# A change to a kernel

A Trainium2 kernel in raw Bass. Each change is traced through the code before it is run; then its result is given, and at the end why.

## The kernel

This version passes the check below. Parts that the changes do not touch are left out, as marked.

~~~python
from contextlib import ExitStack
import concourse.bass as bass
from concourse import mybir
F32 = mybir.dt.float32
F32R = mybir.dt.float32r
BF16 = mybir.dt.bfloat16
I32 = mybir.dt.int32
ALU = mybir.AluOpType
ACT = mybir.ActivationFunctionType
AX = mybir.AxisListType
HEADS = 16
DK = 8
EPS = 1e-5
HI = 64
LK = 78
# ... lines 16 to 18 left out
def flamingo(nc, x, ctx_in, g_xattn, g_ffn, Wq, bq, Wk, bk, Wv, bv, Wo, bo, Wg, bg, W1, b1, W2, b2, out):
    B, T, D = x.shape
    KV, DC = ctx_in.shape[1:]
    CB = 4
    QUADS = B // CB
    XB = 8
    LOADS = B // XB
    HALF = HEADS // 2
    RK = KV - HI
    RR = HALF * RK
    CH = 4
    PAIR = 2 * DK
    CT = 2 * PAIR
    SCALE = float(1.0 / (DK ** 0.5))
    E, _, F = W1.shape
    FC = F // 128
    TILE = 256
    SUB = TILE // 128
    TILES = 2 * B * T // TILE + E
# ... lines 38 to 43 stand in the diff
    O_W2 = F + FC
    O_B2 = O_W2 + FC * D
    BUNDLE = O_B2 + D
# ... lines 47 to 53 stand in the diff
        def ps(name, shape, dt=F32):
            return es.enter_context(nc.psum_tensor(name, shape, dt))
        def sem(name):
            return es.enter_context(nc.semaphore(name))
        ident = sb("ident", [128, 128])
# ... lines 59 to 66 left out
        gate = sb("gate", [128, 2])
# ... lines 68 to 97 left out
        rank_e = sb("rank_e", [T, E])
        ones = sb("ones", [T, T], BF16)
        before = sb("before", [T, T], BF16)
# ... lines 101 to 105 left out
        top = sb("top", [T, B, 2])
        onehot = sb("onehot", [T, XB, 2, E])
        chosen = sb("chosen", [T, XB + 1, E], BF16)
        weight = sb("weight", [T, B, 2])
        row_stat = sb("row_stat", [T, B])
        base = sb("base", [T, E])
        region = sb("region", [T, E])
        place = sb("place", [T, XB, E])
        slot_f = sb("slot_f", [T, XB, 2])
        labels = sb("labels", [T, XB, 2, 2], I32)
# ... lines 116 to 140 stand in the diff
                size *= d
            view = space[:, start:start + size]
            if len(dims) == 2:
                return view.rearrange("p (a b) -> p a b", b=dims[1])
# ... lines 145 to 157 stand in the diff
        xgT = late_keys[:, 4 * F:4 * F + 2 * TILE].rearrange("p (u s) -> p u s", u=2)
        xgT_low = late_keys[:, 4 * F + 2 * TILE:4 * F + 4 * TILE].rearrange("p (u s) -> p u s", u=2)
        s_ps = ps("s_ps", [T, 4, 512])
        pair_ps = ps("pair_ps", [128, 2, 512])
        av_ps = ps("av_ps", [T, 512])
# ... lines 163 to 168 stand in the diff
        kv_weights_in = sem("kv_weights_in")
# ... lines 170 to 188 left out
        turn_sb = sem("turn_sb")
# ... lines 190 to 192 left out
        s_done = sem("s_done")
        max_done = sem("max_done")
        less_done = sem("less_done")
        exp_done = sem("exp_done")
        ptA_ps = sem("ptA_ps")
        ptB_ps = sem("ptB_ps")
        ptA_sb = sem("ptA_sb")
        ptB_sb = sem("ptB_sb")
        av_done = sem("av_done")
# ... lines 202 to 204 left out
        cc_done = sem("cc_done")
        xbo_done = sem("xbo_done")
        x2_done = sem("x2_done")
        logit_done = sem("logit_done")
# ... lines 209 to 216 left out
        chain = sem("chain")
        pool_passed = sem("pool_passed")
# ... lines 219 to 223 left out
        route = sem("route")
# ... lines 225 to 230 stand in the diff
        scattered = [sem(f"scattered{u}") for u in range(ROWS_DEEP)]
        xg_in = [sem(f"xg_in{u}") for u in range(2)]
# ... lines 233 to 236 left out
        xgT_ps = sem("xgT_ps")
        xgT_high = sem("xgT_high")
        xgT_sb = sem("xgT_sb")
        h_ps = sem("h_ps")
# ... lines 241 to 247 stand in the diff
        res_chain = sem("res_chain")
        res_done = sem("res_done")
# ... lines 250 to 257 stand in the diff
        KM_IN = 16 * HEADS
        def steps(eng, step):
            for k in range(FIRST, START * XB):
                step(k, k % XB, k // XB)
# ... lines 262 to 268 stand in the diff
        def has_turn(k):
            return has(k, 0) or has(k, 3) or has(k, 5)
        def group(u, turn):
            return turn - 1 if u >= 5 else turn - 2
# ... lines 273 to 280 left out
        def quad(k, u, turn):
            late_half = u // CB
            return turn * 2 + (1 + late_half), turn + late_half, u % CB
        def has_quad(k):
            return not isinstance(k, int) or 0 <= k // CB + 1 < QUADS
# ... lines 286 to 299 stand in the diff
        def _(sp):
            def load_ctx(c, u):
                if c >= 2:
                    sp.wait_ge(ctxT_ps, c - 1)
                src = ctx_in[c * CB:(c + 1) * CB]
                sp.dma_start(ctx_rows[:, u, :, 0:DC], src.rearrange("b p d -> p b d")).then_inc(ctx_rows_in[u], 16)
# ... lines 306 to 337 left out
            for c in range(QUADS):
# ... lines 339 to 341 left out
                    load_ctx(c + 2, c % 2)
# ... lines 343 to 375 stand in the diff
                sp.dma_start(picked[:, u], expert_out[bass.ds(c * (RB * T * 2), RB * T * 2), :].rearrange(
# ... lines 377 to 383 left out
        def _(pool):
            made = [0]
            def make(instruction):
                made[0] += 1
                instruction.then_inc(const_made, 1)
                pool.wait_ge(const_made, made[0])
# ... lines 390 to 397 left out
            def routing_consts(k):
                if k == 0:
                    make(nc.gpsimd.memset(ones[:, :], 1.0))
                    make(nc.gpsimd.affine_select(out=before[:, :], in_=ones[:, :], compare_op=ALU.is_gt, fill=0.0,
                                                 base=0, pattern=[[1, T]], channel_multiplier=-1))
# ... lines 403 to 416 stand in the diff
                    make(nc.gpsimd.memset(empty[:, :, :, :], 0.0))
                if k == 3:
                    make(nc.gpsimd.iota(empty[:, :, :, D].bitcast(I32), pattern=[[TILE, 2], [1, SUB]],
                                        base=2 * B * T, channel_multiplier=SUB))
            def step(k, u, turn):
                if has_norm(k):
                    pool.wait_ge(var_done, k + 2)
                    if isinstance(k, int) and k == -1:
                        pool.wait_ge(masks_made, 4)
                    nc.gpsimd.sem_inc(pool_passed)
# ... lines 427 to 450 left out
                if has(k, 21):
# ... lines 452 to 455 left out
                    nc.gpsimd.sem_inc(pool_passed)
                    for c in range(2):
                        nc.gpsimd.indirect_dma_start(
                            out=routed, out_offset=bass.IndirectOffsetOnAxis(
                                ap=nrow[:, d, c, D + 1:D + 2].bitcast(I32), axis=0),
                            in_=nrow[:, d, c, 0:D + 1], in_offset=None).then_inc(scattered[d], 16)
# ... lines 462 to 477 stand in the diff
            act.dma_start(wk[DC:DC + 1, :], bk.rearrange("(a n) -> a n", a=1)).then_inc(kv_weights_in, 16)
# ... lines 479 to 483 left out
            act.dma_start(gate[:, 0:1], g_xattn.partition_broadcast(128)).then_inc(gates_done, 16)
            act.dma_start(gate[:, 1:2], g_ffn.partition_broadcast(128)).then_inc(gates_done, 16)
# ... lines 486 to 572 left out
            def tile_step(k, u):
                if has_tile(k, 0):
                    act.wait_ge(xgT_ps, k + 1)
                    if has_tile(k, 2):
                        act.wait_ge(h_ps, k - 1)
                    nc.scalar.activation(xgT[:, u, :], misc_ps[:, 0:TILE], ACT.Copy).then_inc(xgT_high, 1)
                if has_tile(k, 1):
                    v = 1 - u
                    act.wait_ge(h_ps, k)
                    act.wait_ge(w2_done, k)
                    if has_tile(k, 3):
                        act.wait_ge(y_ps, k - 2)
# ... lines 585 to 591 stand in the diff
                              xs[:, bass.ds(i * RB, RB), :]).then_inc(res_out, 16)
            act.wait_ge(res_out, 16 * (B // RB))
        @block.vector
        def _(dve):
# ... lines 596 to 608 left out
            nc.vector.tensor_copy(
                v_rest[:, :, :, :, :].rearrange("p u b x (c s d) -> p (u b x) c s d", s=2, d=PAIR)[:, :, :, 1],
                restmask[:, :].rearrange("p (c d) -> p c d", d=PAIR).unsqueeze(1).broadcast_to(
                    [RR, 2 * CB * 2, CH, PAIR])).then_inc(masks_made, 1)
# ... lines 613 to 618 stand in the diff
                    dve.wait_ge(s_done, 2 * b + (x + 1))
                    at(dve, less_done, 2 * b + (x - 1))
                    nc.vector.tensor_reduce(
                        mx[:, x, :],
                        s_ps[:, 2 * x:2 * x + 2, 0:CH * LK].rearrange("q t (r k) -> q t r k", k=LK)[:, :, :, 0:KV],
                        AX.X, ALU.max).then_inc(max_done, 1)
# ... lines 625 to 682 left out
                def routing_end(g):
# ... lines 684 to 704 left out
                    if u == 3:
                        dve.wait_ge(route, first + 21)
                        nc.vector.tensor_reduce(slot_f[:, :, :], onehot[:, :, :, :], AX.X, ALU.add).then_inc(route, 1)
                    if u == 4:
# ... lines 709 to 711 left out
                        nc.vector.tensor_copy(labels[:, :, :, 0], result_row[:, bass.ds(g * XB, XB), :]).then_inc(route, 1)
                def places(g):
# ... lines 714 to 723 stand in the diff
                if has(k, 2):
# ... lines 725 to 817 left out
                if has(k, 20):
                    g, j, d, uses = row_of(u, turn, 20)
# ... lines 820 to 825 stand in the diff
                    low = w1_low[:, e * F:(e + 1) * F]
                    nc.vector.tensor_tensor(low.bitcast(F32R), low, experts[:, e, 0:F], ALU.subtract).then_inc(w1_split, 1)
                if has_quad(k):
                    c, _, phase = quad(k, u, turn)
                    if phase == 0:
                        dve.wait_ge(ctxT_sb, c + 1)
                        at(dve, v_rest_ps, c)
                        rows = ctxT[:, :].rearrange("p (b k) -> p b k", b=CB)
                        nc.vector.tensor_copy(
                            ctx_pairs[:, :, :].rearrange("p b (i k) -> p b i k", i=2),
                            rows[:, :, 0:HI].unsqueeze(2).broadcast_to([DC + 1, CB, 2, HI])).then_inc(copies_done, 1)
# ... lines 837 to 925 stand in the diff
                    dve.wait_ge(picked_in[u], i * 16 + 16)
# ... lines 927 to 936 left out
        def _(pe):
# ... lines 938 to 944 left out
            def quad_read(k, u, turn):
# ... lines 946 to 950 left out
                if phase == 2:
                    pe.wait_ge(v_even_done, c + 1)
# ... lines 953 to 958 stand in the diff
# ... lines 959 to 961 left out
                    pe.wait_ge(km_in[half], (turn if u == 0 else turn + 1) * KM_IN)
# ... lines 963 to 965 left out
                    for n, (qpart, kpart) in enumerate(((0, 0), (1, 0), (0, 1))):
                        for t in range(4):
                            rows = slice(32 * t, 32 * t + 32)
                            last = nc.tensor.matmul(s_ps[:, t, 0:CH * LK], qst[rows, v, qpart, :],
                                                    km[rows, half, kpart, j].rearrange("p r k -> p (r k)"),
# ... lines 971 to 982 stand in the diff
# ... lines 983 to 1016 left out
                if has_quad(k):
# ... lines 1018 to 1041 left out
                    if phase == 3:
# ... lines 1043 to 1047 left out
                        last.then_inc(v_rest_ps, 1)
                if has(k, 1):
# ... lines 1050 to 1056 stand in the diff
                if has_turn(k):
                    if has(k, 2):
                        pe.wait_ge(ptB_sb, 2 * k - 2)
# ... lines 1060 to 1073 left out
                if has_turn(k):
                    if has_quad(k):
                        quad_read(k, u, turn)
# ... lines 1077 to 1082 stand in the diff
                        last = nc.tensor.matmul(misc_ps[:, 0:T], wq[:, :], tT[:, 0:T], start=True, stop=True)
                    if has(k, 3):
                        last = nc.tensor.matmul(misc_ps[:, T:2 * T], tT[:, T:2 * T], wo[:, :], start=True, stop=True)
                    if has(k, 5):
                        if isinstance(k, int) and k == 5:
# ... lines 1088 to 1093 stand in the diff
                if has(k, 2):
# ... lines 1095 to 1097 left out
                    last.then_inc(back_ps, 1)
# ... lines 1099 to 1103 left out
            def tile_step(k, u):
                if has_tile(k, 0):
                    pe.wait_ge(xg_in[u], (k // 2) * 16 + 16 if isinstance(k, int) else (k - u) * 8 + 16)
# ... lines 1107 to 1112 stand in the diff
                    pe.wait_ge(xgT_sb, k)
                    pe.wait_ge(w1_done, 2 * k)
                    if has_tile(k, 3):
                        pe.wait_ge(h_sb, (k - 2) * FC)
                    for c in range(FC):
                        dst = st_ps[:, v, c // 2, (c % 2) * TILE:(c % 2 + 1) * TILE]
                        high = w1_now[:, v, c * 128:(c + 1) * 128]
                        low = w1_low_now[:, v, c * 128:(c + 1) * 128]
                        nc.tensor.matmul(dst, high, xgT[:, v, :], start=True, stop=False)
                        nc.tensor.matmul(dst, low, xgT[:, v, :], start=False, stop=False)
                        last = nc.tensor.matmul(dst, high, xgT_low[:, v, :], start=False, stop=True)
                    last.then_inc(h_ps, 1)
                if has_tile(k, 2):
                    pe.wait_ge(h_sb, (k - 1) * FC)
                    pe.wait_ge(w2_done, k - 1)
                    if has_tile(k, 4):
                        pe.wait_ge(y_done, k - 3)
                    for s_ in range(SUB):
                        for c in range(FC):
                            last = nc.tensor.matmul(pair_ps[:, u, s_ * D:(s_ + 1) * D],
                                                    hT[:, u, c, s_ * 128:(s_ + 1) * 128],
# ... lines 1134 to 1141 stand in the diff
def kernel(**inputs):
# ... lines 1143 to 1156 left out
~~~

## The check

Each version is built for the chip and then run in the instruction-level simulator with its race detector on. The run must end, and the outputs must be finite and agree with the reference within bounds. A version can fail by a data race, a semaphore race, a deadlock, NaN or inf, wrong values, a read of memory that it has not written, or a refusal by the build. The simulator fills memory that was never written with NaN and refuses most reads of bytes that still belong to an earlier tile. The race detector takes semaphore waits and drains, with what follows from them, as order. Queue order serves between TensorE's matmuls and transposes, except in the row-tile case below; on another engine it does not order a compute instruction's write after an earlier compute instruction's read, whatever the distance. It also counts as data races, when nothing orders them, two engines on one PSUM bank and 32-partition quadrant, reads included; two matmuls from different row tiles of one tiling mode into one bank and quadrant; and two Pool instructions in which different Q7 cores both read or both write the same 16 partitions, the cores being counted from each operand's start partition. A wait on an engine's compute instruction covers its earlier compute instructions. Most reads of SBUF or PSUM bytes last written under another tensor's name are refused, padding included.

## Change 1, to the kernel above

~~~diff
--- before.py
+++ after.py
@@ -38,6 +38,9 @@
     ROWS_DEEP = 8
     REGION = B * T + TILE
     ROUTE = 26
+    Y_DEEP = 8
+    EARLY = 40
+    EARLY_GROUPS = 6
     RB = 4
     PICKS = 4
     O_B1 = F
@@ -47,7 +50,7 @@
     NORMS = B + 8
     es = ExitStack()
     with es:
-        routed = nc.dram_tensor("routed", (E * REGION + 2 * TILE, D + 1), F32, kind="Internal").ap()
+        routed = nc.dram_tensor("routed", (E * REGION + TILE, D + 1), F32, kind="Internal").ap()
         expert_out = nc.dram_tensor("expert_out", (2 * B * T + 2 * TILE, D), F32, kind="Internal").ap()
         def sb(name, shape, dt=F32):
             return es.enter_context(nc.sbuf_tensor(name, shape, dt))
@@ -116,25 +119,27 @@
         scale_now = sb("scale_now", [T, XB])
         shift_now = sb("shift_now", [T, XB])
         nrow = sb("nrow", [T, ROWS_DEEP, 2, D + 2])
-        ntile = sb("ntile", [T, E])
-        ntile_i = sb("ntile_i", [T, E], I32)
-        cum = sb("cum", [T, 2, E])
-        first_row = sb("first_row", [T, E])
-        row_step = sb("row_step", [1, E - 1])
+        tiles_f = sb("tiles_f", [T, E])
+        tiles_i = sb("tiles_i", [T, E], I32)
+        whole = sb("whole", [T, E])
+        up_to = sb("up_to", [T, E, E])
+        up_to_tiles = sb("up_to_tiles", [T, E, E])
+        cum = sb("cum", [T, 2 * E])
+        rest_first = sb("rest_first", [T, E])
+        first_row = sb("first_row", [T, 2 * E + 1])
+        row_step = sb("row_step", [T, 2 * E])
+        expert_step = sb("expert_step", [T, 2 * E])
+        reached = sb("reached", [T, 2 * E])
+        reached_by = sb("reached_by", [T, 2 * E])
+        tile_no = sb("tile_no", [T, 1])
+        tile_rows = sb("tile_rows", [T, 1])
+        tile_f = sb("tile_f", [T, 2])
+        tile_table = sb("tile_table", [1, 2, 2, TILES], I32)
         fill_row = sb("fill_row", [1, E], I32)
-        tile_no = sb("tile_no", [1, TILES])
-        spare = sb("spare", [1, TILES])
-        reached = sb("reached", [1, TILES, E])
-        row_steps = sb("row_steps", [1, TILES, E - 1])
-        row_f = sb("row_f", [1, TILES])
-        spare_by = sb("spare_by", [1, TILES])
-        tile_f = sb("tile_f", [1, TILES])
-        tile_row = sb("tile_row", [1, TILES], I32)
-        tile_expert = sb("tile_expert", [1, TILES], I32)
         empty = sb("empty", [128, 2, SUB, D + 1])
         result_row = sb("result_row", [T, B, 2], I32)
         row_first = sb("row_first", [128, 2, SUB], I32)
-        row_now = sb("row_now", [128, 2, SUB], I32)
+        row_now = sb("row_now", [128, Y_DEEP, SUB], I32)
         def part(space, start, *dims):
             size = 1
             for d in dims:
@@ -145,13 +150,13 @@
             return view.rearrange("p (a b c) -> p a b c", b=dims[1], c=dims[2])
         O_XG = max(2 * BUNDLE + 2 * FC * TILE, PICKS * RB * 2 * D)
         O_YB = O_XG + 2 * SUB * (D + 1)
-        late = sb("late", [128, O_YB + 2 * SUB * D])
+        late = sb("late", [128, O_YB + Y_DEEP * SUB * D])
         v_pairs = late[:, 0:2 * CB * HALF * CT].rearrange("p (u b j c) -> p u b j c", u=2, b=CB, j=HALF)
         wbuf = part(late, 0, 2, BUNDLE)
         hT = part(late, 2 * BUNDLE, 2, FC, TILE)
         picked = part(late, 0, PICKS, RB, 2 * D)
         xg = part(late, O_XG, 2, SUB, D + 1)
-        yb = part(late, O_YB, 2, SUB, D)
+        yb = part(late, O_YB, Y_DEEP, SUB, D)
         late_keys = km[:, :, :, :, :, :].rearrange("p u t b r k -> p (u t b r k)")
         w1_now = late_keys[:, 0:2 * F].rearrange("p (u f) -> p u f", u=2)
         w1_low_now = late_keys[:, 2 * F:4 * F].rearrange("p (u f) -> p u f", u=2)
@@ -163,6 +168,8 @@
         misc_ps = ps("misc_ps", [128, 512])
         turned_rows = pair_ps[:, 1, T:4 * T]
         count_ps = s_ps[:, 2, CH * LK + 8:CH * LK + 8 + (XB + 1) * E]
+        last_count_ps = av_ps[:, 0:(XB + 1) * E]
+        table_ps = [misc_ps[0:1, 2 * T + 16:2 * T + 16 + 2 * TILES], av_ps[0:1, T:T + 2 * TILES]]
         st_ps = s_ps[:, :, :].rearrange("p (v c) n -> p v c n", v=2)
         const_made = sem("const_made")
         masks_made = sem("masks_made")
@@ -225,6 +232,7 @@
         count_done = sem("count_done")
         fill_known = sem("fill_known")
         filled = sem("filled")
+        tile_columns = sem("tile_columns")
         table_done = sem("table_done")
         row_x = sem("row_x")
         row_label = sem("row_label")
@@ -241,7 +249,7 @@
         h_sb = sem("h_sb")
         y_ps = sem("y_ps")
         y_done = sem("y_done")
-        y_out = [sem(f"y_out{u}") for u in range(2)]
+        y_out = [sem(f"y_out{u}") for u in range(Y_DEEP)]
         row_first_done = sem("row_first_done")
         row_now_done = sem("row_now_done")
         picked_in = [sem(f"picked_in{u}") for u in range(PICKS)]
@@ -250,8 +258,9 @@
         res_out = sem("res_out")
         block = es.enter_context(nc.Block())
         FIRST = -CB
-        LAST_STEP = B + 21
-        ALL_CONSTS = 15
+        LATE = B + 5
+        LATE_STEPS = 16
+        ALL_CONSTS = 19
         SPLIT = 16
         START = 4
         TURNS = B // XB - 1 - START
@@ -262,7 +271,7 @@
             with eng.Fori(0, TURNS) as i:
                 for u in range(XB):
                     step(i * XB + (START * XB + u), u, i + START)
-            for k in range(B - XB, LAST_STEP):
+            for k in range(B - XB, LATE):
                 step(k, k % XB, k // XB)
         def has(k, lag):
             return not isinstance(k, int) or 0 <= k - lag < B
@@ -286,14 +295,15 @@
         def half_of(u, lag):
             b = (u - lag) % XB
             return (b // CB) % 2, b % CB
-        def tile_steps(eng, step):
-            for k in range(4):
-                step(k, k % 2)
-            with eng.Fori(0, (TILES - 4) // 2) as i:
-                for u in range(2):
-                    step(i * 2 + (4 + u), u)
-            for k in range(TILES, TILES + 2):
-                step(k, k % 2)
+        def tile_steps(eng, step, tile_step, body):
+            for t in range(LATE_STEPS):
+                step(LATE + t, (LATE + t) % XB, (LATE + t) // XB)
+                tile_step(t, t % body)
+            with eng.Fori(0, (TILES - LATE_STEPS) // body) as i:
+                for u in range(body):
+                    tile_step(i * body + (LATE_STEPS + u), u)
+            for t in range(TILES, TILES + 2):
+                tile_step(t, t % body)
         def has_tile(k, lag):
             return not isinstance(k, int) or 0 <= k - lag < TILES
         @block.sync
@@ -343,33 +353,38 @@
                 mask_keys(c, c % 2)
                 if c in (2, 3, 5, 7):
                     load_experts((2, 3, 5, 7).index(c))
+            def load_tile(table, i, u):
+                idx = tile_table[0:1, table, 0, i:i + 1] if isinstance(i, int) else tile_table[0:1, table, 0, bass.ds(i, 1)]
+                row = sp.value_load(idx, min_val=0, max_val=E * REGION)
+                if not isinstance(i, int) or i >= 2:
+                    sp.wait_ge(xgT_ps, i - 1)
+                    sp.wait_ge(row_first_done, i - 1)
+                sp.dma_start(xg[:, u], routed[bass.ds(row, TILE), :].rearrange("(p s) d -> p s d", s=SUB)).then_inc(xg_in[u], 16)
             sp.wait_ge(const_made, ALL_CONSTS)
-            for u in range(2):
-                sp.dma_start(routed[E * REGION + u * TILE:E * REGION + (u + 1) * TILE, :].rearrange(
-                    "(p s) d -> p s d", s=SUB), empty[:, u]).then_inc(filled, 16)
+            sp.dma_start(routed[E * REGION:E * REGION + TILE, :].rearrange("(p s) d -> p s d", s=SUB),
+                         empty[:, 0]).then_inc(filled, 16)
+            sp.wait_ge(table_done, 1)
+            for u in range(ROWS_DEEP):
+                sp.wait_ge(scattered[u], 32 * EARLY_GROUPS)
+            for i in range(LATE_STEPS):
+                load_tile(0, i, i % 2)
             sp.wait_ge(fill_known, 1)
             for e in range(E):
                 row = sp.value_load(fill_row[0:1, e:e + 1], min_val=0, max_val=E * REGION - TILE)
                 sp.dma_start(routed[bass.ds(row, TILE), :].rearrange("(p s) d -> p s d", s=SUB),
                              empty[:, e % 2]).then_inc(filled, 16)
-            sp.wait_ge(filled, 16 * (E + 2))
-            sp.wait_ge(table_done, 1)
+            with sp.Fori(0, (EARLY - LATE_STEPS) // 2) as i:
+                for u in range(2):
+                    load_tile(0, i * 2 + (u + LATE_STEPS), u)
+            sp.wait_ge(filled, 16 * (E + 1))
+            sp.wait_ge(table_done, 2)
             for u in range(ROWS_DEEP):
                 sp.wait_ge(scattered[u], 32 * (B // ROWS_DEEP))
-            def load_tile(i, u):
-                row = sp.value_load(tile_row[0:1, i:i + 1] if isinstance(i, int) else tile_row[0:1, bass.ds(i, 1)],
-                                    min_val=0, max_val=E * REGION + TILE)
-                if not isinstance(i, int):
-                    sp.wait_ge(xgT_ps, i - 1)
-                    sp.wait_ge(row_first_done, i - 1)
-                sp.dma_start(xg[:, u], routed[bass.ds(row, TILE), :].rearrange("(p s) d -> p s d", s=SUB)).then_inc(xg_in[u], 16)
-            for u in range(2):
-                load_tile(u, u)
-            with sp.Fori(0, TILES // 2 - 1) as i:
+            with sp.Fori(0, (TILES - EARLY) // 2) as i:
                 for u in range(2):
-                    load_tile(i * 2 + (u + 2), u)
-            for u in range(2):
-                sp.wait_ge(y_out[u], 16 * SUB * (TILES // 2))
+                    load_tile(1, i * 2 + (u + EARLY), u)
+            for u in range(Y_DEEP):
+                sp.wait_ge(y_out[u], 16 * SUB * (TILES // Y_DEEP))
             def load_picked(c, u):
                 if not isinstance(c, int):
                     sp.wait_ge(res_done, (c - (PICKS - 1)) * RB)
@@ -403,14 +418,19 @@
                 if k == 1:
                     make(nc.gpsimd.iota(rank_e[:, :], pattern=[[-1, E]], base=E, channel_multiplier=0,
                                         allow_small_or_imprecise_dtypes=True))
-                    make(nc.gpsimd.iota(tile_no[:, :], pattern=[[1, TILES]], base=0, channel_multiplier=0,
+                    make(nc.gpsimd.iota(tile_no[:, :], pattern=[[0, 1]], base=0, channel_multiplier=1,
                                         allow_small_or_imprecise_dtypes=True))
+                    make(nc.gpsimd.iota(tile_rows[:, :], pattern=[[0, 1]], base=0, channel_multiplier=TILE,
+                                        allow_small_or_imprecise_dtypes=True))
+                    make(nc.gpsimd.iota(first_row[:, 2 * E:2 * E + 1], pattern=[[0, 1]], base=E * REGION,
+                                        channel_multiplier=-TILE, allow_small_or_imprecise_dtypes=True))
+                    make(nc.gpsimd.memset(expert_step[:, :], 1.0))
+                    make(nc.gpsimd.memset(expert_step[:, E - 1:E], 1.0 - E))
+                    make(nc.gpsimd.memset(expert_step[:, 2 * E - 1:2 * E], 0.0))
                     make(nc.gpsimd.iota(base[:, :], pattern=[[REGION, E]], base=0, channel_multiplier=0,
                                         allow_small_or_imprecise_dtypes=True))
                     make(nc.gpsimd.iota(region[:, :], pattern=[[REGION, E]], base=0, channel_multiplier=0,
                                         allow_small_or_imprecise_dtypes=True))
-                    make(nc.gpsimd.iota(spare[:, :], pattern=[[0, TILES // 2], [TILE, 2]], base=E * REGION,
-                                        channel_multiplier=0, allow_small_or_imprecise_dtypes=True))
                 if k == 2:
                     make(nc.gpsimd.iota(result_row[:, :, :], pattern=[[2 * T, B], [1, 2]], base=0,
                                         channel_multiplier=2))
@@ -462,16 +482,23 @@
                 if isinstance(k, int):
                     routing_consts(k)
             steps(pool, step)
-            with pool.Fori(0, TILES // 2) as i:
-                for u in range(2):
-                    k = i * 2 + u
-                    pool.wait_ge(row_now_done, k + 1)
-                    pool.wait_ge(y_done, k + 1)
-                    nc.gpsimd.sem_inc(pool_passed)
-                    for s_ in range(SUB):
-                        nc.gpsimd.indirect_dma_start(
-                            out=expert_out, out_offset=bass.IndirectOffsetOnAxis(ap=row_now[:, u, s_:s_ + 1], axis=0),
-                            in_=yb[:, u, s_, :], in_offset=None).then_inc(y_out[u], 16)
+            def results(k, u):
+                pool.wait_ge(row_now_done, k + 1)
+                pool.wait_ge(y_done, k + 1)
+                nc.gpsimd.sem_inc(pool_passed)
+                for s_ in range(SUB):
+                    nc.gpsimd.indirect_dma_start(
+                        out=expert_out, out_offset=bass.IndirectOffsetOnAxis(ap=row_now[:, u, s_:s_ + 1], axis=0),
+                        in_=yb[:, u, s_, :], in_offset=None).then_inc(y_out[u], 16)
+            for t in range(LATE_STEPS):
+                step(LATE + t, (LATE + t) % XB, (LATE + t) // XB)
+                if t >= 3:
+                    results(t - 3, (t - 3) % Y_DEEP)
+            for t in range(LATE_STEPS - 3, LATE_STEPS):
+                results(t, t % Y_DEEP)
+            with pool.Fori(0, (TILES - LATE_STEPS) // Y_DEEP) as i:
+                for u in range(Y_DEEP):
+                    results(i * Y_DEEP + (LATE_STEPS + u), u)
         @block.scalar
         def _(act):
             act.dma_start(wk[0:DC, :], Wk).then_inc(kv_weights_in, 16)
@@ -585,7 +612,8 @@
                     for c in range(FC):
                         nc.scalar.activation(hT[:, v, c, :], st_ps[:, v, c // 2, (c % 2) * TILE:(c % 2 + 1) * TILE],
                                              ACT.Gelu_apprx_tanh, bias=wbuf[:, v, O_B1 + c:O_B1 + c + 1]).then_inc(h_sb, 1)
-            tile_steps(act, tile_step)
+            act.wait_ge(s_done, 2 * B)
+            tile_steps(act, step, tile_step, 2)
             with act.Fori(0, B // RB) as i:
                 act.wait_ge(res_done, i * RB + RB)
                 act.dma_start(out[bass.ds(i * RB, RB)].rearrange("b p d -> p b d"),
@@ -613,6 +641,47 @@
             for half in range(2):
                 nc.vector.memset(km[:, half, :, :, :, :].bitcast(F32), 0.0).then_inc(masks_made, 1)
             nc.vector.memset(chosen[:, XB, :], 0.0).then_inc(masks_made, 1)
+            made = [0]
+            def link(instruction):
+                made[0] += 1
+                instruction.then_inc(chain, 1)
+                dve.wait_ge(chain, made[0])
+            def early_table(n):
+                early = cum[:, 0:E]
+                early_first = first_row[:, 0:E]
+                if n == 0:
+                    dve.wait_ge(route, (EARLY_GROUPS - 1) * ROUTE + 20)
+                    link(nc.vector.tensor_tensor(tiles_f[:, :], base[:, :], region[:, :], ALU.subtract))
+                    link(nc.vector.tensor_copy(tiles_i[:, :], tiles_f[:, :]))
+                    link(nc.vector.tensor_scalar(tiles_i[:, :], tiles_i[:, :], TILE.bit_length() - 1, None,
+                                                 ALU.arith_shift_right))
+                    link(nc.vector.tensor_tensor(up_to[:, :, :], rank_e[:, :].unsqueeze(1).broadcast_to([T, E, E]),
+                                                 rank_e[:, :].unsqueeze(2).broadcast_to([T, E, E]), ALU.is_ge))
+                if n == 1:
+                    link(nc.vector.tensor_copy(whole[:, :], tiles_i[:, :]))
+                    link(nc.vector.tensor_tensor(up_to_tiles[:, :, :], up_to[:, :, :],
+                                                 whole[:, :].unsqueeze(1).broadcast_to([T, E, E]), ALU.mult))
+                    link(nc.vector.tensor_reduce(early, up_to_tiles[:, :, :], AX.X, ALU.add))
+                if n == 2:
+                    link(nc.vector.tensor_tensor(early_first, early, whole[:, :], ALU.subtract))
+                    link(nc.vector.scalar_tensor_tensor(out=early_first, in0=early_first, scalar=-float(TILE),
+                                                        in1=region[:, :], op0=ALU.mult, op1=ALU.add))
+                    link(nc.vector.scalar_tensor_tensor(out=rest_first[:, :], in0=whole[:, :], scalar=float(TILE),
+                                                        in1=region[:, :], op0=ALU.mult, op1=ALU.add))
+                if n == 3:
+                    link(nc.vector.tensor_tensor(row_step[:, 0:E - 1], first_row[:, 1:E], first_row[:, 0:E - 1],
+                                                 ALU.subtract))
+                    link(nc.vector.tensor_scalar(reached[:, 0:E - 1], cum[:, 0:E - 1], tile_no[:, 0:1], None, ALU.is_le))
+                    link(nc.vector.tensor_tensor(reached_by[:, 0:E - 1], reached[:, 0:E - 1], row_step[:, 0:E - 1],
+                                                 ALU.mult))
+                if n == 4:
+                    link(nc.vector.tensor_reduce(tile_f[:, 0:1], reached_by[:, 0:E - 1], AX.X, ALU.add))
+                    link(nc.vector.tensor_tensor(tile_f[:, 0:1], tile_f[:, 0:1], tile_rows[:, :], ALU.add))
+                    nc.vector.tensor_reduce(tile_f[:, 1:2], reached[:, 0:E - 1], AX.X, ALU.add).then_inc(tile_columns, 1)
+                if n == 6:
+                    nc.vector.tensor_copy(tile_table[:, 0, :, :], table_ps[0].rearrange("p (a n) -> p a n", a=2)
+                                          ).then_inc(table_done, 1)
+                    dve.wait_ge(table_done, 1)
             def step(k, u, turn):
                 def maxima(x):
                     b = k - 1
@@ -714,10 +783,11 @@
                     first = g * ROUTE
                     dve.wait_ge(count_done, g + 1)
                     dve.wait_ge(route, first + 18)
-                    nc.vector.tensor_tensor(place[:, :, :], count_ps[:, 0:XB * E].rearrange("p (b e) -> p b e", e=E),
+                    now_ps = last_count_ps if k >= LATE else count_ps
+                    nc.vector.tensor_tensor(place[:, :, :], now_ps[:, 0:XB * E].rearrange("p (b e) -> p b e", e=E),
                                             base[:, :].unsqueeze(1).broadcast_to([T, XB, E]), ALU.add).then_inc(route, 1)
                     dve.wait_ge(route, first + 19)
-                    nc.vector.tensor_tensor(base[:, :], count_ps[:, XB * E:(XB + 1) * E], base[:, :],
+                    nc.vector.tensor_tensor(base[:, :], now_ps[:, XB * E:(XB + 1) * E], base[:, :],
                                             ALU.add).then_inc(route, 1)
                 if has(k, 1):
                     maxima(0)
@@ -820,6 +890,8 @@
                     dve.wait_ge(route, g * ROUTE + ROUTE)
                     at(dve, scattered[d], uses * 32)
                     nc.vector.tensor_copy(nrow[:, d, :, D:D + 2].bitcast(I32), labels[:, j, :, :]).then_inc(row_label, 1)
+                if EARLY_GROUPS * XB + 12 <= k < EARLY_GROUPS * XB + 19:
+                    early_table(k - EARLY_GROUPS * XB - 12)
                 if SPLIT < k <= SPLIT + E:
                     e = k - SPLIT - 1
                     dve.wait_ge(w1_high, e + 1)
@@ -837,89 +909,96 @@
                         nc.vector.tensor_copy(
                             ctx_rest[:, :, :].rearrange("p b (h k) -> p b h k", h=HALF),
                             rows[:, :, HI:KV].unsqueeze(2).broadcast_to([DC + 1, CB, HALF, RK])).then_inc(copies_done, 1)
-            for k in range(FIRST, LAST_STEP):
+            for k in range(FIRST, LATE):
                 step(k, k % XB, k // XB)
-            made = [0]
-            def link(instruction):
-                made[0] += 1
-                instruction.then_inc(chain, 1)
-                dve.wait_ge(chain, made[0])
-            dve.wait_ge(route, B // XB * ROUTE)
-            nc.vector.tensor_copy(fill_row[:, :], base[0:1, :]).then_inc(fill_known, 1)
-            link(nc.vector.scalar_tensor_tensor(out=ntile[:, :], in0=base[:, :], scalar=float(TILE - 1), in1=region[:, :],
-                                                op0=ALU.add, op1=ALU.subtract))
-            link(nc.vector.tensor_copy(ntile_i[:, :], ntile[:, :]))
-            link(nc.vector.tensor_scalar(ntile_i[:, :], ntile_i[:, :], TILE.bit_length() - 1, None,
-                                         ALU.arith_shift_right))
-            link(nc.vector.tensor_copy(ntile[:, :], ntile_i[:, :]))
-            link(nc.vector.tensor_copy(cum[:, 0, :], ntile[:, :]))
-            c = 0
-            step_ = 1
-            while step_ < E:
-                nc.vector.tensor_copy(cum[:, 1 - c, 0:step_], cum[:, c, 0:step_]).then_inc(chain, 1)
-                made[0] += 1
-                link(nc.vector.tensor_tensor(cum[:, 1 - c, step_:E], cum[:, c, step_:E], cum[:, c, 0:E - step_],
-                                             ALU.add))
-                c = 1 - c
-                step_ *= 2
-            link(nc.vector.tensor_tensor(first_row[:, :], cum[:, c, :], ntile[:, :], ALU.subtract))
-            link(nc.vector.scalar_tensor_tensor(out=first_row[:, :], in0=first_row[:, :], scalar=-float(TILE),
-                                                in1=region[:, :], op0=ALU.mult, op1=ALU.add))
-            link(nc.vector.tensor_tensor(row_step[:, :], first_row[0:1, 1:E], first_row[0:1, 0:E - 1], ALU.subtract))
-            link(nc.vector.tensor_tensor(reached[:, :, :],
-                                         tile_no[:, :].unsqueeze(2).broadcast_to([1, TILES, E]),
-                                         cum[0:1, c, :].unsqueeze(1).broadcast_to([1, TILES, E]), ALU.is_ge))
-            link(nc.vector.tensor_tensor(row_steps[:, :, :], reached[:, :, 0:E - 1],
-                                         row_step[:, :].unsqueeze(1).broadcast_to([1, TILES, E - 1]), ALU.mult))
-            link(nc.vector.tensor_reduce(row_f[:, :], row_steps[:, :, :], AX.X, ALU.add))
-            link(nc.vector.scalar_tensor_tensor(out=row_f[:, :], in0=tile_no[:, :], scalar=float(TILE), in1=row_f[:, :],
-                                                op0=ALU.mult, op1=ALU.add))
-            link(nc.vector.tensor_scalar(row_f[:, :], row_f[:, :], first_row[0:1, 0:1], None, ALU.add))
-            link(nc.vector.tensor_tensor(spare_by[:, :], spare[:, :], row_f[:, :], ALU.subtract))
-            link(nc.vector.tensor_tensor(spare_by[:, :], spare_by[:, :], reached[:, :, E - 1], ALU.mult))
-            link(nc.vector.tensor_tensor(row_f[:, :], row_f[:, :], spare_by[:, :], ALU.add))
-            link(nc.vector.tensor_copy(tile_row[:, :], row_f[:, :]))
-            link(nc.vector.tensor_reduce(tile_f[:, :], reached[:, :, 0:E - 1], AX.X, ALU.add))
-            nc.vector.tensor_copy(tile_expert[:, :], tile_f[:, :]).then_inc(table_done, 1)
-            link(nc.vector.tensor_tensor(row_stat[:, :], top[:, :, 0], top[:, :, 1], ALU.add))
-            link(nc.vector.tensor_scalar(row_stat[:, :], row_stat[:, :], 1e-8, None, ALU.add))
-            link(nc.vector.reciprocal(row_stat[:, :], row_stat[:, :]))
-            link(nc.vector.tensor_tensor(weight[:, :, :], top[:, :, 0:2],
-                                         row_stat[:, :].unsqueeze(2).broadcast_to([T, B, 2]), ALU.mult))
-            link(nc.vector.tensor_scalar(weight[:, :, :], weight[:, :, :], gate[:, 1:2], None, ALU.mult))
-            dve.wait_ge(table_done, 1)
+            def late_table(t):
+                late = cum[:, E:2 * E]
+                late_first = first_row[:, E:2 * E]
+                if t == 6:
+                    dve.wait_ge(route, B // XB * ROUTE - 6)
+                    nc.vector.tensor_copy(fill_row[:, :], base[0:1, :]).then_inc(fill_known, 1)
+                    link(nc.vector.scalar_tensor_tensor(out=tiles_f[:, :], in0=base[:, :], scalar=float(TILE - 1),
+                                                        in1=region[:, :], op0=ALU.add, op1=ALU.subtract))
+                    link(nc.vector.tensor_copy(tiles_i[:, :], tiles_f[:, :]))
+                if t == 7:
+                    link(nc.vector.tensor_scalar(tiles_i[:, :], tiles_i[:, :], TILE.bit_length() - 1, None,
+                                                 ALU.arith_shift_right))
+                    link(nc.vector.tensor_copy(tiles_f[:, :], tiles_i[:, :]))
+                if t == 8:
+                    link(nc.vector.tensor_tensor(tiles_f[:, :], tiles_f[:, :], whole[:, :], ALU.subtract))
+                    link(nc.vector.tensor_tensor(up_to_tiles[:, :, :], up_to[:, :, :],
+                                                 tiles_f[:, :].unsqueeze(1).broadcast_to([T, E, E]), ALU.mult))
+                if t == 9:
+                    link(nc.vector.tensor_reduce(late, up_to_tiles[:, :, :], AX.X, ALU.add))
+                    link(nc.vector.tensor_scalar(late, late, cum[:, E - 1:E], None, ALU.add))
+                if t == 10:
+                    link(nc.vector.tensor_tensor(late_first, late, tiles_f[:, :], ALU.subtract))
+                    link(nc.vector.scalar_tensor_tensor(out=late_first, in0=late_first, scalar=-float(TILE),
+                                                        in1=rest_first[:, :], op0=ALU.mult, op1=ALU.add))
+                if t == 11:
+                    link(nc.vector.tensor_tensor(row_step[:, :], first_row[:, 1:2 * E + 1], first_row[:, 0:2 * E],
+                                                 ALU.subtract))
+                    link(nc.vector.tensor_scalar(reached[:, :], cum[:, :], tile_no[:, 0:1], None, ALU.is_le))
+                if t == 12:
+                    link(nc.vector.tensor_tensor(reached_by[:, :], reached[:, :], row_step[:, :], ALU.mult))
+                    link(nc.vector.tensor_reduce(tile_f[:, 0:1], reached_by[:, :], AX.X, ALU.add))
+                    link(nc.vector.tensor_tensor(tile_f[:, 0:1], tile_f[:, 0:1], tile_rows[:, :], ALU.add))
+                if t == 13:
+                    link(nc.vector.tensor_tensor(reached_by[:, :], reached[:, :], expert_step[:, :], ALU.mult))
+                    nc.vector.tensor_reduce(tile_f[:, 1:2], reached_by[:, :], AX.X, ALU.add).then_inc(tile_columns, 1)
+                if t == 14:
+                    link(nc.vector.tensor_tensor(row_stat[:, :], top[:, :, 0], top[:, :, 1], ALU.add))
+                    link(nc.vector.tensor_scalar(row_stat[:, :], row_stat[:, :], 1e-8, None, ALU.add))
+                    link(nc.vector.reciprocal(row_stat[:, :], row_stat[:, :]))
+                if t == 15:
+                    link(nc.vector.tensor_tensor(weight[:, :, :], top[:, :, 0:2],
+                                                 row_stat[:, :].unsqueeze(2).broadcast_to([T, B, 2]), ALU.mult))
+                    link(nc.vector.tensor_scalar(weight[:, :, :], weight[:, :, :], gate[:, 1:2], None, ALU.mult))
+                    dve.wait_ge(xgT_ps, t + 1)
+                    nc.vector.tensor_copy(tile_table[:, 1, :, :], table_ps[1].rearrange("p (a n) -> p a n", a=2)
+                                          ).then_inc(table_done, 1)
+                    dve.wait_ge(table_done, 2)
+            dve.wait_ge(s_done, 2 * B)
+            dve.wait_ge(av_done, 2 * B)
             dve.wait_ge(experts_in, 16 * (1 + 2 * FC))
             dve.wait_ge(w1_split, E)
             def tile_step(k, u):
                 if has_tile(k, 0):
-                    idx = tile_expert[0:1, k:k + 1] if isinstance(k, int) else tile_expert[0:1, bass.ds(k, 1)]
+                    v = u % 2
+                    idx = tile_table[0:1, 0, 1, k:k + 1] if isinstance(k, int) else tile_table[0:1, 1, 1, bass.ds(k, 1)]
                     e = dve.value_load(idx, min_val=0, max_val=E - 1)
                     if has_tile(k, 2):
                         dve.wait_ge(h_ps, k - 1)
-                    nc.vector.tensor_copy(w1_now[:, u, :],
+                    nc.vector.tensor_copy(w1_now[:, v, :],
                                           arena[:, bass.ds(e * BUNDLE, F)].bitcast(F32R)).then_inc(w1_done, 1)
-                    nc.vector.tensor_copy(w1_low_now[:, u, :],
+                    nc.vector.tensor_copy(w1_low_now[:, v, :],
                                           arena[:, bass.ds(e * F + E * BUNDLE, F)].bitcast(F32R)).then_inc(w1_done, 1)
                     dve.wait_ge(xgT_high, k + 1)
-                    nc.vector.tensor_tensor(xgT_low[:, u, :], misc_ps[:, 0:TILE], xgT[:, u, :].bitcast(F32),
+                    nc.vector.tensor_tensor(xgT_low[:, v, :], misc_ps[:, 0:TILE], xgT[:, v, :].bitcast(F32),
                                             ALU.subtract).then_inc(xgT_sb, 1)
                 if has_tile(k, 2):
-                    if has_tile(k, 4):
-                        dve.wait_ge(y_out[u], (k - u) * 8 * SUB - 16 * SUB)
+                    v = u % 2
+                    w = (u - 2) % Y_DEEP
+                    if has_tile(k, 2 + Y_DEEP):
+                        uses = (k - 2) // Y_DEEP * 16 * SUB if isinstance(k, int) else (
+                            (k - u) * (16 * SUB // Y_DEEP) if u >= 2 else (k - u) * (16 * SUB // Y_DEEP) - 16 * SUB)
+                        dve.wait_ge(y_out[w], uses)
                     dve.wait_ge(row_first_done, k - 1)
-                    nc.vector.tensor_copy(row_now[:, u, :], row_first[:, u, :]).then_inc(row_now_done, 1)
+                    nc.vector.tensor_copy(row_now[:, w, :], row_first[:, v, :]).then_inc(row_now_done, 1)
                     dve.wait_ge(y_ps, k - 1)
-                    nc.vector.tensor_tensor(yb[:, u], pair_ps[:, u, 0:TILE].rearrange("p (s d) -> p s d", s=SUB),
-                                            wbuf[:, u, O_B2:BUNDLE].unsqueeze(1).broadcast_to([128, SUB, D]), ALU.add).then_inc(y_done, 1)
+                    nc.vector.tensor_tensor(yb[:, w], pair_ps[:, v, 0:TILE].rearrange("p (s d) -> p s d", s=SUB),
+                                            wbuf[:, v, O_B2:BUNDLE].unsqueeze(1).broadcast_to([128, SUB, D]), ALU.add).then_inc(y_done, 1)
                 if has_tile(k, 0):
                     if has_tile(k, 2):
                         dve.wait_ge(row_now_done, k - 1)
-                    nc.vector.tensor_copy(row_first[:, u, :], xg[:, u, :, D].bitcast(I32)).then_inc(row_first_done, 1)
+                    nc.vector.tensor_copy(row_first[:, v, :], xg[:, v, :, D].bitcast(I32)).then_inc(row_first_done, 1)
                     if has_tile(k, 2):
                         dve.wait_ge(y_done, k - 1)
-                    nc.vector.tensor_copy(wbuf[:, u, F:BUNDLE],
+                    nc.vector.tensor_copy(wbuf[:, v, F:BUNDLE],
                                           arena[:, bass.ds(e * BUNDLE + F, BUNDLE - F)]).then_inc(w2_done, 1)
-            tile_steps(dve, tile_step)
+                if isinstance(k, int):
+                    late_table(k)
+            tile_steps(dve, step, tile_step, Y_DEEP)
             with dve.Fori(0, B // RB // PICKS) as i:
                 for u in range(PICKS):
                     c = i * PICKS + u
@@ -953,6 +1032,12 @@
                     pe.wait_ge(v_odd_done, c + 1)
                 if phase == 3:
                     pe.wait_ge(v_rest_done, c + 1)
+            def turn_table(n):
+                pe.wait_ge(tile_columns, n + 1)
+                for a in range(2):
+                    last = nc.tensor.transpose(table_ps[n][:, a * TILES:(a + 1) * TILES], tile_f[0:TILES, a:a + 1],
+                                               ident[0:TILES, 0:TILES])
+                return last
             def step(k, u, turn):
                 def scores():
                     b = k - 1
@@ -971,12 +1056,12 @@
                                                     start=(n == 0), stop=(n == 2))
                             if n == 2 and t % 2 == 1:
                                 last.then_inc(s_done, 1)
-                def counts(g):
+                def counts(g, now_ps=count_ps):
                     pe.wait_ge(route, g * ROUTE + 17)
-                    nc.tensor.matmul(count_ps, before[:, :], chosen[:, :, :].rearrange("p b e -> p (b e)"),
+                    nc.tensor.matmul(now_ps, before[:, :], chosen[:, :, :].rearrange("p b e -> p (b e)"),
                                      start=True, stop=False, skip_group_check=True)
                     for j in range(XB):
-                        last = nc.tensor.matmul(count_ps[:, (j + 1) * E:], ones[:, :],
+                        last = nc.tensor.matmul(now_ps[:, (j + 1) * E:], ones[:, :],
                                                 chosen[:, j, :].unsqueeze(1).broadcast_to([T, XB - j, E]),
                                                 start=False, stop=True, skip_group_check=True)
                     last.then_inc(count_done, 1)
@@ -1050,7 +1135,7 @@
                     scores()
                 elif has_group(k, u) and u == 3:
                     pe.wait_ge(exp_done, 2 * B)
-                    counts(group(u, turn))
+                    counts(group(u, turn), last_count_ps if k >= LATE else count_ps)
                 if has(k, 2):
                     turn_weights(k - 2, 1)
                     weighted(0)
@@ -1077,6 +1162,8 @@
                     else:
                         projections_read(k - 1)
                     pe.wait_ge(turn_sb, k + 1)
+                    if isinstance(k, int) and k == EARLY_GROUPS * XB + 19:
+                        pe.wait_ge(table_done, 1)
                     if has(k, 0):
                         if isinstance(k, int) and k == 0:
                             pe.wait_ge(q_weights_in, 32)
@@ -1088,6 +1175,8 @@
                             pe.wait_ge(wg_in, 32)
                         last = nc.tensor.matmul(misc_ps[:, 2 * T:2 * T + E], tT[:, 2 * T:3 * T], wg[:, :],
                                                 start=True, stop=True)
+                    if isinstance(k, int) and k == EARLY_GROUPS * XB + 18:
+                        last = turn_table(0)
                     last.then_inc(proj_ps, 1)
                 if has(k, 1):
                     less_maxima(1)
@@ -1107,6 +1196,8 @@
                     at(pe, xgT_sb, k)
                     for s_ in range(SUB):
                         last = nc.tensor.transpose(misc_ps[:, s_ * 128:(s_ + 1) * 128], xg[:, u, s_, 0:D], ident[:, :])
+                    if isinstance(k, int) and k == LATE_STEPS - 1:
+                        last = turn_table(1)
                     last.then_inc(xgT_ps, 1)
                 if has_tile(k, 1):
                     v = 1 - u
@@ -1134,8 +1225,14 @@
                                                     wbuf[:, u, O_W2 + c * D:O_W2 + (c + 1) * D],
                                                     start=(c == 0), stop=(c == FC - 1))
                     last.then_inc(y_ps, 1)
-            pe.wait_ge(table_done, 1)
-            tile_steps(pe, tile_step)
+            pe.wait_ge(logit_done, B)
+            pe.wait_ge(turn_sb, B + 5)
+            pe.wait_ge(exp_done, 2 * B)
+            pe.wait_ge(ptA_sb, 2 * B)
+            pe.wait_ge(ptB_sb, 2 * B)
+            pe.wait_ge(cc_done, B)
+            pe.wait_ge(route, (B // XB - 2) * ROUTE + 20)
+            tile_steps(pe, step, tile_step, 2)
 _INS = ['x', 'ctx_512', 'g_xattn', 'g_ffn', 'L0_xattn_Wq', 'L0_xattn_bq', 'L0_xattn_Wk', 'L0_xattn_bk', 'L0_xattn_Wv',
         'L0_xattn_bv', 'L0_xattn_Wo', 'L0_xattn_bo', 'L0_ffn_Wg', 'L0_ffn_bg', 'L0_ffn_W1', 'L0_ffn_b1', 'L0_ffn_W2',
         'L0_ffn_b2']
~~~

### Trace

1. Hunks in order.
 - Constants Y_DEEP=8, EARLY=40, EARLY_GROUPS=6. `routed` loses one spare tile. `expert_out` keeps `2 * TILE` padding rows.
 - Table tensors replaced; `row_now` and `yb` go from 2 to 8 slots.
 - New PSUM views `last_count_ps` (av_ps) and `table_ps` (misc_ps, av_ps); semaphore `tile_columns`; `y_out` becomes eight semaphores.
 - Main steps end at LATE=B+5; 16 late steps interleave with tiles.
 - SP: one spare fill, early loads from table 0, fills, then loads from table 1.
 - Pool: constants, `results(k, u)`, slot k%8.
 - ACT: wait on `s_done`, then interleaved steps.
 - DVE: `early_table`, `late_table`, other count bank, 8-deep results.
 - PE: `turn_table(0/1)`, counts into av_ps, waits before the tiles.

2. Sizes. `wo` output fills `misc_ps[:, T:2 * T]`, and xg rows of D are transposed into 128-column pieces, so T = D = 128. B and E are in unprinted inputs. B=64 and E=8 fit the constants: 6 groups hold 6·8·128·2/256 = 48 tiles' worth of rows, and eight floors lose at most 7, leaving at least 41 whole tiles for EARLY=40. TILES = 64+8 = 72. Trips are (72-16)/8=7, (72-16)/2=28 and (72-40)/2=16, all exact. The last misc_ps column is 256+16+144 = 416, within 512.

3. Constants. The `spare` iota goes; tile_rows, the first_row tail and three memsets arrive: 15-1+5 = 19. This equals ALL_CONSTS. The overlapping memsets on `expert_step` are separated by `pool.wait_ge(const_made, made[0])`.

4. Are the tables right? Early: cum is an inclusive sum of whole tiles; `reached` is cum[e] <= n. Row = region[e]-256·(tiles before e)+256n. Late: `rest_first` adds the whole tiles already taken, and cum continues from cum[E-1]. At the end of early, expert = 7+(1-8) = 0, then it counts to 7 and stays. Past the end, first_row[16] = 67584-256n plus 256n gives 67584 = E*REGION, the single spare tile. Values are exact in fp32. Tiles 0..39 agree in both tables.

5. Does symbolic `k >= LATE` arise on PE? The call stands in an `elif` after `scores()`; score steps inside the Fori appear to take the first arm. DVE uses `range(FIRST, LATE)`, all ints. Group 6 is counted at k=67 into count_ps, group 7 at k=75 into av_ps.

6. Can PE hidden outputs overwrite count_ps of group 6? `pe.wait_ge(route, (B // XB - 2) * ROUTE + 20)` waits for value 176, the base update of group 6. That closes it. av_ps is free for group 7 by `cc_done` at the end and DVE's reads by route. Table 1 goes into av_ps at tile 15 after `tile_columns` 2, which DVE raises at t=13, after its count reads.

7. Table 0: PE writes it at k=66 after the other projections; DVE copies it at k=66, and PE waits `table_done` 1 at k=67. DVE's own wait for proj_ps lies in left-out lines; nothing printed decides it.

8. Deadlock? SP needs scattered[7]=192, batch 47; its scatter at lag 21 comes at k=68, before LATE=69. PE tile 15 waits for DVE t=13; DVE tile 15 waits for xgT_ps 16. Pool results(12) at t=15 needs y_done 13, made in DVE tile 14, and Pool step(LATE+14) is already past. SP's fills need DVE t=6, reached while loads 0..15 flow. No cycle appears.

9. Are early reads of `routed` safe? They touch whole tiles below the group-5 base; later scatters go at or above it, and fills at or above the final base. `fill_row` is copied after route 202, which is 7·26+20, the last base add. Dynamic rows are disjoint.

10. y_out counts. Int k=10, w=0: 8//8·32 = 32, one use. k=18 (u=2): (k-u)·4 = 64, tiles 0 and 8. k=16 (u=0, w=6): 64-32 = 32, tile 6. Slot reuse of yb and row_now is covered. DVE reads wbuf and pair_ps with v=u%2.

11. What rows do tiles write in `expert_out`? Padding rows carry labels from `empty`, `base=2 * B * T, pattern=[[TILE, 2], [1, SUB]]`: two sets, 16384..16639 and 16640..16895. The old code loaded spare tiles alternately from two spare areas (`[TILE, 2]` in `spare`), and tile k's results waited for y_out of tile k-2. Thus two tiles in flight had different padding sets. Now the spare tile is one, filled from `empty[:, 0]`, so every spare tile scatters to rows 16384..16639.

12. How many spares? With eight experts whose counts are not multiples of 256, the ceilings sum to 64+(8 minus the fractions), typically about 68, leaving tiles 68..71 spare. Take 70 and 71: slots 6 and 7. Pool waits row_now_done and y_done for each, then issues `indirect_dma_start(out=expert_out, ...)` on y_out[6] and y_out[7]. DVE waits for y_out[6] only when it refills slot 6, eight tiles later, which never happens here. Could another wait order them? y_done 72 follows from PE and DVE work, none of which waits on y_out[6] for tile 70. SP's final waits come after both.

13. Does the common Pool queue order them? The Trainium skill's DMA page says two DMAs through the same engine are not ordered, and only the completion semaphore gives order. So these are two writes to the same DRAM rows with no order. Real tiles show it too: last tiles of experts e and e+2 both carry padding set e%2, and may lie fewer than eight tiles apart among roughly 27 late tiles.

14. Would values suffer? The padding rows are never picked, as `picked` covers result rows only; outputs stay right. The fault would be a race report only. At least one spare tile always exists, and two or more are likely.

15. Weighing. Space changes are small: yb grows 6 KiB per partition, while the removed [1, TILES, E] tables return about 5 KiB. The tables, counts and waits hold. The fault met is the write-write overlap on the padding rows of `expert_out` once eight results may be in flight. The remaining doubt is whether the detector resolves indirect rows and treats one Pool queue as unordered. The forecast is a data race.

Verdict before the run: it fails with a data race (chance of passing: 36 in 100).

### Result

The version failed with a data race.

~~~text
RaceCondition: Single-core race (core 0)
WRITE(expert_out) without proper synchronization with prior op WRITE(expert_out) that updates y_out6 to 192, but this WRITE only waited on y_out6 >= 160. Both are SDMA packets (numbered per (queue, engine) ring, over the whole run, in the order their producers registered them): prior is packet #221 on SWDGE queue 0 (qPoolDynamic) engine 14; current is packet #232 on SWDGE queue 0 (qPoolDynamic) engine 8: different SDMA engines of one queue, and nothing but a waited semaphore orders packets across engines. Remedy: wait the earlier DMA's semaphore before issuing the later one, or keep every pack [cut]
Prior Instruction I-2563 :  PL DMACopy out=[dt.float32@expert_out_set:[[128, 16896], [1, 128]]] in=[dt.float32@late_set+6540:[[6924, 128], [1, 128]], dt.int32@row_now_set+13:[[16, 128], [1, 1]], R[Pool_last_index_2561]] queue=qPoolDynamic mode=Copy oob_is_err=True cce_op=AluOpType.bypass single_packet=False ant_dge_precooked=False  update:S[y_out6]+=16
Current Instruction I-2538 :  PL DMACopy out=[dt.float32@expert_out_set:[[128, 16896], [1, 128]]] in=[dt.float32@late_set+5900:[[6924, 128], [1, 128]], dt.int32@row_now_set+8:[[16, 128], [1, 1]], R[Pool_last_index_2536]] queue=qPoolDynamic mode=Copy oob_is_err=True cce_op=AluOpType.bypass single_packet=False ant_dge_precooked=False  update:S[y_out4]+=16
~~~

## Trying a fix

Step 13 found it: `row_now_set+13` and `y_out6` to 192 name tile 46, second half; `row_now_set+8` on `y_out4` is tile 52, and 160 counts slot 6 only through tile 38. The message is cut in its remedy. Each slot needs its own padding rows.

~~~diff
--- before.py
+++ after.py
@@ -52,5 +52,5 @@
     with es:
         routed = nc.dram_tensor("routed", (E * REGION + TILE, D + 1), F32, kind="Internal").ap()
-        expert_out = nc.dram_tensor("expert_out", (2 * B * T + 2 * TILE, D), F32, kind="Internal").ap()
+        expert_out = nc.dram_tensor("expert_out", (2 * B * T + Y_DEEP * TILE, D), F32, kind="Internal").ap()
         def sb(name, shape, dt=F32):
             return es.enter_context(nc.sbuf_tensor(name, shape, dt))
@@ -141,4 +141,5 @@
         row_first = sb("row_first", [128, 2, SUB], I32)
         row_now = sb("row_now", [128, Y_DEEP, SUB], I32)
+        pad_row = sb("pad_row", [128, Y_DEEP, SUB], I32)
         def part(space, start, *dims):
             size = 1
@@ -261,5 +262,5 @@
         LATE = B + 5
         LATE_STEPS = 16
-        ALL_CONSTS = 19
+        ALL_CONSTS = 20
         SPLIT = 16
         START = 4
@@ -438,4 +439,6 @@
                 if k == 3:
                     make(nc.gpsimd.iota(empty[:, :, :, D].bitcast(I32), pattern=[[TILE, 2], [1, SUB]],
+                                        base=2 * B * T + Y_DEEP * TILE, channel_multiplier=SUB))
+                    make(nc.gpsimd.iota(pad_row[:, :, :], pattern=[[TILE, Y_DEEP], [1, SUB]],
                                         base=2 * B * T, channel_multiplier=SUB))
             def step(k, u, turn):
@@ -985,5 +988,6 @@
                         dve.wait_ge(y_out[w], uses)
                     dve.wait_ge(row_first_done, k - 1)
-                    nc.vector.tensor_copy(row_now[:, w, :], row_first[:, v, :]).then_inc(row_now_done, 1)
+                    nc.vector.tensor_tensor(row_now[:, w, :], row_first[:, v, :], pad_row[:, w, :],
+                                            ALU.min).then_inc(row_now_done, 1)
                     dve.wait_ge(y_ps, k - 1)
                     nc.vector.tensor_tensor(yb[:, w], pair_ps[:, v, 0:TILE].rearrange("p (s d) -> p s d", s=SUB),
~~~

Real labels lie below 2 * B * T and survive the minimum; padding labels lie above every `pad_row` value, so each padding element takes a row fixed by slot, partition and half. Tiles in different slots never share a row, and one slot's tiles are ordered by `y_out[w]`. `pad_row` is ready through `ALL_CONSTS`, now 20, the loads and `xgT_high`. It costs 64 bytes per partition. Faults in later tiles remain the risk. Chance of passing: 80 in 100.

The patched version passed the check.

The pass confirms that no reported write-write overlap remains on `expert_out`; the patched version was not run on a chip. The patch cures the fault and adds no wait between the scatters: all eight result slots stay. The only added wait is the one inside `make`, on Pool, for the constant `pad_row`. It costs the 64 bytes and 6 · 256 = 1536 more rows in `expert_out`. No hunk was tested alone. The second label set in `empty[:, e % 2]` is now redundant but harmless.

## Why change 1 failed

The deciding rule comes from the message and the Trainium skill's DMA page: with no drain between them, only a waited completion semaphore orders a DMA's write after an earlier DMA's write on another SDMA engine of the queue. Before the change, two slots kept only neighbouring tiles in flight, and neighbouring experts' last tiles and neighbouring spares had different label sets. The overlap would be real on a chip, but `picked` reads only result rows, so by the code no output is harmed.

The trace in hindsight. The forecast was right. Steps 11 to 13 decided it; step 13's case, last tiles of experts e and e+2 under eight apart, fits the message, while step 12's spare tiles 70 and 71 are not the pair reported.

One false number stands in step 15: "the removed [1, TILES, E] tables return about 5 KiB". `reached` and `row_steps` return 2304+2016 = 4320 bytes, and 6336 with the seven one-row tables.

Step 11's "Thus two tiles in flight had different padding sets" does not hold for every input: an odd count of real tiles would put a spare of set 1 right after expert 7's last tile, which is also of set 1.

Step 2 inferred B and E; the message's 16896 rows confirm B·T = 8192. Step 7 leaned on left-out lines; the patched version's pass supports it under the check. The message settles one half of step 15's doubt: the checker does not take the one Pool queue as order across engines. The patched version's pass settles the other half: it scatters into the same tensor from eight slots with no new wait between them, so the checker must resolve the indirect rows. No second fault showed.

To carry over. When a ring of scatter buffers is deepened, check whether any scatters now in flight together can name the same destination rows, dummy padding rows included: the wait before a slot's reuse orders the slot's earlier scatter before that reuse and what follows it, but not before the scatters issued in between from the other slots.
